# A change to a kernel

A Trainium2 kernel in raw Bass. Each change is traced through the code before it is run; then its result is given, and at the end why.

## The inputs

The reference program's inputs, by name, type and shape:

~~~text
L0_attn_x: float32 [16, 256, 128]
L0_attn_w: float32 [384, 128]
L0_attn_w_out: float32 [128, 128]
L0_ffn_Wqkv: float32 [6, 128, 3072]
L0_ffn_q_scale: float32 [6, 64]
L0_ffn_k_scale: float32 [6, 64]
L0_ffn_Wo: float32 [6, 1024, 128]
L0_ffn_ln_g: float32 [6, 128]
L0_ffn_ln_b: float32 [6, 128]
L0_ffn_W1: float32 [6, 128, 682]
L0_ffn_b1: float32 [6, 682]
L0_ffn_W2: float32 [6, 341, 128]
L0_ffn_b2: float32 [6, 128]
~~~

## The kernel

This version passes the check below. Parts that the changes do not touch are left out, as marked.

~~~python
from contextlib import ExitStack
import numpy as np
import concourse.bass as bass
from concourse import mybir
from concourse.alu_op_type import AluOpType as ALU
F32 = mybir.dt.float32
F32R = mybir.dt.float32r
BF16 = mybir.dt.bfloat16
I32 = mybir.dt.int32
ACT = mybir.ActivationFunctionType
AX = mybir.AxisListType
P = 128
NB, T, D = 16, 256, 128
NT = T // P
DEPTH, HEADS, DH, WIN = 6, 16, 64, 32
INNER = HEADS * DH
FF = int(D * 4 * 2 / 3)
FFB = [(0, 128), (128, 128), (256, FF - 256)]
LH = 8
NP8 = HEADS // 2
EPS_LN, EPS_L2SQ, EPS_K = 1e-5, 1e-24, 1e-6
RSQRT_SEED = float(0x5F3759DF)
NEWTON = 3
RSQ_STEPS = 3 + 3 * NEWTON
GRP = 2 * T
SLOTS = [
    ("A", "xs", 0), ("C", "wo", 0), ("C", "x1", 0), ("B", "qk", 0), ("A", "proj", 0), ("C", "mean", 0),
    ("A", "proj", 1), ("A", "proj", 2), ("B", "pt", 0), ("B", "qk", 1), ("B", "pv", 0), ("A", "proj", 3),
    ("C", "var", 0), ("A", "proj", 4), ("B", "pt", 1), ("B", "qk", 2), ("B", "pv", 1), ("B", "ot", 0),
    ("A", "proj", 5), ("A", "proj", 6), ("B", "pt", 2), ("B", "qk", 3), ("B", "pv", 2), ("B", "ot", 1),
    ("A", "proj", 7), ("A", "v", 0), ("A", "v", 1), ("B", "pt", 3), ("A", "v", 2), ("B", "pv", 3),
    ("B", "ot", 2), ("N", "rsqrt", 0), ("A", "v", 3), ("C", "ln", 0), ("A", "v", 4), ("B", "ot", 3), ("A", "v", 5),
    ("C", "w1", 0), ("A", "v", 6), ("C", "w1", 1), ("A", "v", 7), ("C", "w1", 2), ("A", "tr", 0), ("A", "tr", 1),
    ("C", "w2", 0), ("A", "tr", 2), ("A", "tr", 3), ("A", "tr", 4), ("A", "tr", 5), ("A", "tr", 6), ("A", "tr", 7),
]
PROJ_ORDER = [(k, n) for s, k, n in SLOTS if s == "A" and k in ("proj", "v")]
TRB_ORDER = [(k, n) for s, k, n in SLOTS if s == "B" and k in ("pt", "ot")]
class Count:
    def __init__(self, sem, per):
        self.sem, self.per = sem, per
    def at(self, batch, n):
        return batch * self.per + n
def build(nc, x_in, w_in, w_out_in, Wqkv, q_scale, k_scale, Wo, ln_g, ln_b, W1, b1, W2, b2,
          rotary, masks, ident_in, pick_in, gather_in, seg_in, out):
    ctx = ExitStack()
    with ctx:
        def sb(name, shape, dt=F32):
            return ctx.enter_context(nc.sbuf_tensor(name, shape, dt))
        def ps(name, shape, dt=F32):
            return ctx.enter_context(nc.psum_tensor(name, shape, dt))
        def sem(name):
            return ctx.enter_context(nc.semaphore(name))
        counts = []
        def per_batch(name, per):
            counts.append(Count(sem(name), per))
            return counts[-1]
        X = sb("X", [P, NB * T])
# ... lines 58 to 65 left out
        wo = sb("wo", [P, 8, D])
        w1 = sb("w1", [P, 2 * FF])
        w2 = sb("w2", [P, 3, D])
# ... lines 69 to 92 left out
        V = sb("V", [P, 4, 2, 4, 2, DH + 1])
        mx = sb("mx", [P, 2, 8])
        Pr = sb("Pr", [P, 2, 512])
        PT = sb("PT", [P, 2, 512])
        rs = sb("rs", [P, 2, 4])
        On = sb("On", [P, 2, 512])
        OT = sb("OT", [P, 8, T])
        xres = sb("xres", [P, T])
        x1 = sb("x1", [P, T])
# ... lines 102 to 167 left out
        rope_sum = per_batch("rope_sum", 8)
        rsq_step = per_batch("rsq_step", RSQ_STEPS)
        normed_p = per_batch("normed_p", 4)
        normed_v = per_batch("normed_v", 4)
# ... lines 172 to 192 left out
        c_h = per_batch("c_h", 3)
        c_x2 = per_batch("c_x2", 1)
        out_rows = out.rearrange("b (t p) c -> p (b t) c", p=P)
        block = ctx.enter_context(nc.Block())
        def pipeline(eng, body, conv_a=None, conv_c=None, loads=None):
            conv_a and conv_a(0)
            body(1, 0, True, False, False, 0)
            body(2, 1, True, True, False, None)
            conv_c and conv_c(0)
            with eng.Fori(0, DEPTH - 1) as l:
                loads and loads(l + 1)
                with eng.Fori(2, NB) as g:
                    body(l * NB + g + 1, g, True, True, True, None)
                conv_a and conv_a(l + 1)
                body(l * NB + NB + 1, 0, True, True, True, l + 1)
                body(l * NB + NB + 2, 1, True, True, True, None)
                conv_c and conv_c(l + 1)
            last = (DEPTH - 1) * NB
            with eng.Fori(2, NB) as g:
                body(last + g + 1, g, True, True, True, None)
            body(last + NB + 1, 0, False, True, True, None)
            body(last + NB + 2, 1, False, False, True, None)
        def run_slots(n, g, has_a, has_b, has_c, layer, steps):
            for stage, kind, i in SLOTS:
                step = steps.get((stage, kind))
                if step is None or not {"A": has_a, "B": has_b, "C": has_c, "N": True}[stage]:
                    continue
                batch = {"A": n, "B": n - 1, "C": n - 2, "N": n}[stage]
                if stage == "N":
                    step(n, has_a, has_c)
                elif stage == "A":
                    step(batch, i, layer)
                elif (stage, kind) == ("C", "ln"):
                    step(batch, n)
                else:
                    step(batch, i)
        def chunk(c):
            return (c // 2) % 2, c % 2, c // 4
        def heads8(ap):
            return ap.rearrange("p (h d) -> p h d", h=8)
        def halves(ap):
            return ap.rearrange("p (h a d) -> p h a d", h=8, a=2)
        def ring3(c):
            return RING3[c]
        def table(t, i):
            return rots[:, t, i, :].rearrange("p (a d) -> p a d", a=2).unsqueeze(1).broadcast_to([P, 8, 2, DH // 2])
        def normalise(eng, c):
            return eng.tensor_tensor(heads8(qn[:, c, :]), heads8(qn[:, c, :]),
                                     rinv[:, 8 * c:8 * c + 8].unsqueeze(2).broadcast_to([P, 8, DH]), ALU.mult)
        RING3 = [0, 1, 2, 0, 1, 2, 0, 1]
        UNIT = [(u // 2, u % 2) for u in range(4)]
        def even_odd(ap, e):
            return ap.rearrange("p j (w e q) -> p j w e q", w=2, e=2)[:, :, :, e, :]
        def hold(eng, held, s, value):
            eng.wait_ge(s, value)
            eng.sem_inc(held, 1)
        def bank_free(eng, a, n):
            kind, i = PROJ_ORDER[n - 2]
            s = raw_copied if kind == "proj" else v_copied
            eng.wait_ge(s.sem, s.at(a if n >= 2 else a - 1, i + 1))
        def window_view(n):
            a = xraw[:, 0:T].rearrange("p (w c) -> p w c", w=4)
            return bass.AP(a.tensor, a.offset, [list(a.ap[0]), [2 * WIN, 4], [WIN, n], [1, DH]])
        W_DMAS = 20
        W_THIRD = INNER
        @block.sync
        def _(sp):
# ... lines 260 to 269 left out
                def col(name, i, src, n=P):
                    sp.dma_start(vec_raw[0:n, i:i + 1], src).then_inc(w_in_sem, 16)
# ... lines 272 to 295 left out
            with sp.Fori(0, NB * T // GRP) as i:
                sp.wait_ge(la_pe.sem, la_pe.at(i, 3))
                sp.dma_start(la_x, X[:, bass.ds(i * GRP, GRP)]).then_inc(la_xin.sem, 16)
            sp.wait_ge(la_out.sem, la_out.at(NB * T // GRP, 1))
            sp.dma_start(out_rows, X1).then_inc(x1_saved, 16)
            sp.wait_ge(ln_cp, 16)
            def place(g):
                return bass.ds(g * T, T)
            def load_x(g):
                sp.dma_start(xraw[0:64, WIN:WIN + T], X[0:64, place(g)]).then_inc(x_loaded.sem, 16)
                sp.dma_start(xraw[64:P, WIN + 1:WIN + T], X[64:P, bass.ds(g * T, T - 1)]).then_inc(x_loaded.sem, 16)
            def body(n, g, has_a, has_b, has_c, layer):
                c = n - 2
                if has_b:
                    if has_c:
                        sp.wait_ge(c_x1.sem, c_x1.at(c, 1))
                    sp.dma_start(xres[:], X[:, place(wrap(g - 1))]).then_inc(xres_loaded.sem, 16)
                if has_a:
                    sp.wait_ge(xs_lo_done.sem, xs_lo_done.at(n, 1))
                    load_x(wrap(g + 1))
                if has_c:
                    sp.wait_ge(c_x2.sem, c_x2.at(c, 1))
                    sp.dma_start(X[:, place(wrap(g - 2))], x2[:]).then_inc(x_stored.sem, 16)
            def wrap(g):
                if isinstance(g, int):
                    return g % NB
                return (g + NB) % NB
            def loads(layer):
                hold(sp, sp_held, w_lo, 3 * layer)
                hold(sp, sp_held, w_c, layer)
                load_weights(layer)
            load_x(0)
            pipeline(sp, body, loads=loads)
            sp.wait_ge(x_stored.sem, x_stored.at(DEPTH * NB, 16))
            sp.wait_ge(x_loaded.sem, x_loaded.at(DEPTH * NB + 1, 32))
            sp.wait_ge(trA_full.sem, trA_full.at(DEPTH * NB, 8))
            sp.wait_ge(x1_saved, 16)
            sp.dma_start(X1, out_rows).then_inc(x1_back, 16)
# ... lines 334 to 339 left out
        def _(pe):
            pe.wait_ge(start, 1)
            pe.wait_ge(const_in, 3 * 16)
            def rows_to_X(first, norm_steps):
                for k in range(8):
                    pe.wait_ge(ln_step, first + norm_steps[k // 2])
                    if first or k >= 2:
                        pe.wait_ge(ln_cp, (8 if first else 0) + k - 1 if not (first and k < 2) else 8)
                    for t in range(4):
                        mm = pe.transpose(b_proj[k % 2][:, t * P:(t + 1) * P], ln_tmp[:, 4 * k + t, :], ident[:])
                    mm.then_inc(ln_tr, 1)
# ... lines 351 to 369 left out
                def vb(m):
                    if m == 0:
                        pe.wait_ge(la_act.sem, la_act.at(i, 3))
                    pe.wait_ge(la_kv.sem, la_kv.at(i - 1, m + 7) if m < 2 else la_kv.at(i, m - 1))
                    pe.matmul(bank[4 + m % 2][:], pick[:, m, :], la_v, start=True, stop=True).then_inc(la_vb.sem, 1)
# ... lines 375 to 388 left out
            def a_proj(a, c, layer):
# ... lines 390 to 400 left out
                pe.matmul(o, xs_hi[:, rows], wqkv_lo[:, cols], start=False, stop=False)
                pe.matmul(o, xs_lo[:, rows], wqkv_hi[:, cols], start=False, stop=True).then_inc(proj_full.sem, 1)
            def a_v(a, n8, layer):
                wp, mo = n8 // 2, n8 % 2
                n = PROJ_ORDER.index(("v", n8))
# ... lines 406 to 409 left out
                def wv(w):
                    return w[:, 2 * INNER:3 * INNER].rearrange("p (i m c) -> p i m c", i=4, m=2)[:, :, mo, :]
                o = b_proj[n % 2][:].rearrange("p (i c) -> p i c", i=4)
                pe.matmul(o, xw_hi[:, wp, keys], wv(wqkv_hi), start=True, stop=False)
                pe.matmul(o, xw_hi[:, wp, keys], wv(wqkv_lo), start=False, stop=False)
                pe.matmul(o, xw_lo[:, wp, keys], wv(wqkv_hi), start=False, stop=True).then_inc(proj_full.sem, 1)
            def a_tr(a, c, layer):
                s = (normed_p, normed_v)[c % 2]
                pe.wait_ge(s.sem, s.at(a, c // 2 + 1))
                pe.wait_ge(trA_copied.sem, trA_copied.at(a, c) if c else trA_copied.at(a - 1, 8))
                for j in range(4):
                    mm = pe.transpose(b_trA[:, j * P:(j + 1) * P], qn[:, c, j * P:(j + 1) * P], ident[:])
                mm.then_inc(trA_full.sem, 1)
            def b_qk(b, u):
                t, par = UNIT[u]
                if u == 0:
                    pe.wait_ge(trA_copied.sem, trA_copied.at(b, 8))
                pe.wait_ge(sim_shift.sem, sim_shift.at(b, u) if u else sim_shift.at(b - 1, 4))
                pe.matmul(b_sim[:], identb[:], maskb[:, 1 if t else 0, :].unsqueeze(1).broadcast_to([P, 8, 2 * WIN]),
                          start=True, stop=False, skip_group_check=True)
                for w in range(4):
                    for m in range(8):
                        slot = (m + w) % 2
                        col = (2 * (m // 2) + slot) * 2 * WIN
                        q0 = t * P + w * WIN
                        mm = pe.matmul(b_sim[w * WIN:(w + 1) * WIN, col:col + 2 * WIN],
                                       qT[64 * par:64 * par + 64, m, q0:q0 + WIN],
                                       kT[64 * par:64 * par + 64, m, q0:q0 + 2 * WIN],
                                       start=False, stop=w == 3 and m == 7, skip_group_check=True)
                mm.then_inc(sim_full.sem, 1)
            def b_pt(b, u):
                pe.wait_ge(p_ready.sem, p_ready.at(b, u + 1))
                trB_free(b, "pt", u)
                for j in range(4):
                    mm = pe.transpose(b_trB[:, j * P:(j + 1) * P], Pr[:, u % 2, j * P:(j + 1) * P], ident[:])
                mm.then_inc(trB_full.sem, 1)
            def trB_free(b, kind, u):
                at = TRB_ORDER.index((kind, u))
                k, n = TRB_ORDER[at - 1]
                batch = b if at else b - 1
                if k == "pt":
                    pe.wait_ge(pt_copied.sem, pt_copied.at(batch, n + 1))
                else:
                    pe.wait_ge(ot_copied.sem, ot_copied.at(batch, n + 1))
# ... lines 454 to 469 left out
            def b_ot(b, u):
                pe.wait_ge(on_done.sem, on_done.at(b, u + 1))
                trB_free(b, "ot", u)
                for j in range(4):
                    mm = pe.transpose(b_trB[:, j * P:(j + 1) * P], On[:, u % 2, j * P:(j + 1) * P], ident[:])
                mm.then_inc(trB_full.sem, 1)
            def c_wo(c, _):
                pe.wait_ge(ot_copied.sem, ot_copied.at(c, 4))
                pe.wait_ge(c_x2.sem, c_x2.at(c - 1, 1))
                for i in range(8):
                    mm = pe.matmul(b_c[:, 0:T], wo[:, i, :], OT[:, i, :], start=i == 0, stop=i == 7)
                mm.then_inc(c_full.sem, 1)
            def c_mean(c, _):
                pe.wait_ge(c_x1.sem, c_x1.at(c, 1))
                pe.wait_ge(c_xs.sem, c_xs.at(c, 1))
                pe.matmul(b_c[:, 0:T], mean_w[:], xsf[:], start=True, stop=True).then_inc(c_full.sem, 1)
            def c_var_(c, _):
                pe.wait_ge(c_d.sem, c_d.at(c, 1))
                pe.wait_ge(c_dsq.sem, c_dsq.at(c, 1))
                for t in range(NT):
                    mm = pe.matmul(b_c[:, t:t + 1], dsq[:, t * P:(t + 1) * P], mean_w[:, 0:1], start=True, stop=True)
                mm.then_inc(c_full.sem, 1)
            def c_ln_(c, n):
                pe.wait_ge(rsq_step.sem, rsq_step.at(n, RSQ_STEPS))
                for t in range(NT):
                    mm = pe.matmul(b_c[:, t * P:(t + 1) * P], rinv[:, 64 + t:65 + t].broadcast_to([P, P]), ident[:],
                                   start=True, stop=True)
                mm.then_inc(c_full.sem, 1)
            def c_w1(c, j):
                f0, n = FFB[j]
                if j == 0:
                    pe.wait_ge(c_ln.sem, c_ln.at(c, 2))
                else:
                    pe.wait_ge(c_h.sem, c_h.at(c, j))
                for part in range(2):
                    cols = slice(part * FF + f0, part * FF + f0 + n)
                    mm = pe.matmul(b_c[0:n, part * T:(part + 1) * T], w1[:, cols], xn[:], start=True, stop=True)
                mm.then_inc(c_full.sem, 1)
            def c_w2(c, _):
                pe.wait_ge(c_h.sem, c_h.at(c, 3))
                for j, (f0, n) in enumerate(FFB):
                    mm = pe.matmul(b_c[:, 0:T], w2[0:n, j, :], hm[0:n, j, :], start=j == 0, stop=j == 2)
                mm.then_inc(c_full.sem, 1)
            steps = {("A", "proj"): a_proj, ("A", "v"): a_v, ("A", "tr"): a_tr, ("B", "qk"): b_qk,
                     ("B", "pt"): b_pt, ("B", "pv"): b_pv, ("B", "ot"): b_ot, ("C", "wo"): c_wo,
                     ("C", "mean"): c_mean, ("C", "var"): c_var_, ("C", "ln"): c_ln_, ("C", "w1"): c_w1, ("C", "w2"): c_w2}
            def conv_c(layer):
                pe.wait_ge(w_c, layer + 1)
            pipeline(pe, lambda *z: run_slots(*z, steps), conv_c=conv_c)
            pe.wait_ge(x_stored.sem, x_stored.at(DEPTH * NB, 16))
            for k in range(8):
                if k >= 2:
                    pe.wait_ge(fin_add, k - 1)
                for t in range(4):
                    i = 4 * k + t
# ... lines 525 to 527 left out
        def _(act):
            act.wait_ge(start, 1)
            def row_norm(first, marks):
                for k in range(4):
                    act.wait_ge(ln_step, first + LN_SUB[k])
                    act.activation(ln_sq[k % 2], ln_tmp[:, 8 * k:8 * k + 8, :], ACT.Square).then_inc(ln_sqd, 1)
                for k in range(8):
                    act.wait_ge(ln_tr, (8 if first else 0) + k + 1)
                    act.activation(X[:, k * 512:(k + 1) * 512], b_proj[k % 2][:], ACT.Copy).then_inc(ln_cp, 1)
            row_norm(0, None)
# ... lines 538 to 546 left out
                act.wait_ge(la_vb.sem, la_vb.at(i - 1, 8))
                act.activation(la_v, bank[2][:], ACT.Copy).then_inc(la_act.sem, 1)
                act.wait_ge(la_ym.sem, la_ym.at(i, 8))
                act.wait_ge(la_pe.sem, la_pe.at(i - 1, 6))
                act.activation(la_y, obank[:, 0, :], ACT.Copy).then_inc(la_act.sem, 1)
            row_norm(LN_ALL, None)
            def a_xs(a, _, layer):
                act.wait_ge(x_loaded.sem, x_loaded.at(a, 32))
                act.wait_ge(proj_full.sem, proj_full.at(a - 1, 16))
                act.activation(xs_hi[:], xraw[:, WIN:WIN + T], ACT.Copy)
                act.activation(xw_hi[:, :, 0:P].rearrange("p w (a c) -> p w a c", a=2), window_view(2), ACT.Copy)
                act.activation(xw_hi[:, :, P:3 * DH], xraw[:, 0:T].rearrange("p (w c) -> p w c", w=4), ACT.Copy).then_inc(xs_hi_done.sem, 1)
            def a_proj(a, c, layer):
                n = PROJ_ORDER.index(("proj", c))
                act.wait_ge(proj_full.sem, proj_full.at(a, n + 1))
                before = (a, c - 3) if c >= 3 else (a - 1, c + 5)
                act.wait_ge(roped.sem, roped.at(before[0], before[1] + 1))
                act.wait_ge(ropes_done.sem, ropes_done.at(before[0], before[1] + 1))
                act.wait_ge(squared.sem, squared.at(before[0], before[1] + 1))
                act.activation(qraw[:, ring3(c), :], b_proj[n % 2][:], ACT.Copy).then_inc(raw_copied.sem, 1)
                act.wait_ge(raw_copied.sem, raw_copied.at(a, c + 1))
                act.wait_ge(ss_done.sem, ss_done.at(a, c - 1) if c >= 2 else ss_done.at(a - 1, c + 7))
                act.activation(sq[:, c % 2, :], qraw[:, ring3(c), :], ACT.Square).then_inc(squared.sem, 1)
            def a_v(a, n8, layer):
                wp, mo = n8 // 2, n8 % 2
                n = PROJ_ORDER.index(("v", n8))
                act.wait_ge(proj_full.sem, proj_full.at(a, n + 1))
                act.wait_ge(o_full.sem, o_full.at(a - 1, 2 if wp < 2 else 4))
                act.activation(V[:, wp, mo, :, :, 0:DH], b_proj[n % 2][:].rearrange("p (i r c) -> p i r c", i=4, r=2),
                               ACT.Copy).then_inc(v_copied.sem, 1)
            def a_tr(a, c, layer):
                kind, hh, t = chunk(c)
                act.wait_ge(trA_full.sem, trA_full.at(a, c + 1))
                if c == 0:
                    act.wait_ge(sim_full.sem, sim_full.at(a - 1, 4))
                pad = WIN if kind else 0
                dst = (kT if kind else qT)[:, 4 * hh:4 * hh + 4, pad + t * P:pad + (t + 1) * P]
                act.activation(dst, b_trA[:].rearrange("p (j q) -> p j q", j=4), ACT.Copy).then_inc(trA_copied.sem, 1)
            def b_qk(b, u):
                act.wait_ge(sim_shift.sem, sim_shift.at(b, u + 1))
                act.activation(Pr[:, u % 2, :], Pr[:, u % 2, :], ACT.Exp, scale=8.0).then_inc(p_ready.sem, 1)
            def b_pt(b, u):
                act.wait_ge(trB_full.sem, trB_full.at(b, TRB_ORDER.index(("pt", u)) + 1))
                act.wait_ge(o_full.sem, o_full.at(b, u - 1) if u >= 2 else o_full.at(b - 1, u + 3))
                act.activation(PT[:, u % 2, :], b_trB[:], ACT.Copy).then_inc(pt_copied.sem, 1)
            def b_ot(b, u):
                t, par = UNIT[u]
                act.wait_ge(trB_full.sem, trB_full.at(b, TRB_ORDER.index(("ot", u)) + 1))
                if u == 0:
                    act.wait_ge(c_full.sem, c_full.at(b - 1, 1))
                src = b_trB[:].rearrange("p (j q) -> p j q", j=4)
                dst = OT[:, 4 * par:4 * par + 4, t * P:(t + 1) * P]
                act.activation(even_odd(dst, 0), even_odd(src, 0), ACT.Copy)
                act.activation(even_odd(dst, 1)[0:64], even_odd(src, 1)[64:P], ACT.Copy)
                act.activation(even_odd(dst, 1)[64:P], even_odd(src, 1)[0:64], ACT.Copy).then_inc(ot_copied.sem, 1)
            def c_x1_(c, _):
                act.wait_ge(c_x1.sem, c_x1.at(c, 1))
                act.activation(xsf[0:64, :], x1[0:64, :], ACT.Copy)
                act.activation(xsf[64:P, 1:T], x1[64:P, 0:T - 1], ACT.Copy).then_inc(c_xs.sem, 1)
            def c_mean(c, _):
                act.wait_ge(c_d.sem, c_d.at(c, 1))
                act.activation(dsq[:], dlt[:], ACT.Square).then_inc(c_dsq.sem, 1)
            def c_w1(c, j):
                f0, n = FFB[j]
                act.wait_ge(c_full.sem, c_full.at(c, 5 + j))
                act.wait_ge(c_h.sem, c_h.at(c, j - 1) if j >= 2 else c_h.at(c - 1, 3))
                act.activation(gel[0:n, j % 2, :], b_c[0:n, T:2 * T], ACT.Gelu, bias=vec[0:n, 6 + j:7 + j]).then_inc(c_gelu.sem, 1)
            steps = {("A", "xs"): a_xs, ("A", "proj"): a_proj, ("A", "v"): a_v, ("A", "tr"): a_tr, ("B", "qk"): b_qk,
                     ("B", "pt"): b_pt, ("B", "ot"): b_ot, ("C", "x1"): c_x1_, ("C", "mean"): c_mean,
                     ("C", "w1"): c_w1}
            def conv_a(layer):
                act.wait_ge(w_in_sem, (layer + 1) * (W_DMAS * 16))
                act.wait_ge(proj_full.sem, proj_full.at(layer * NB, 16))
                for k in range(3):
                    cols = slice(k * W_THIRD, (k + 1) * W_THIRD)
                    act.activation(wqkv_hi[:, cols], wqkv_raw[:, cols], ACT.Copy).then_inc(w_hi, 1)
            def conv_c(layer):
                act.wait_ge(c_x2.sem, c_x2.at(layer * NB, 1))
                f2 = FFB[2][1]
                act.activation(wo[:], wo_raw[:], ACT.Copy)
                act.activation(w1[:], w1_raw[:], ACT.Copy)
                act.activation(w2[:, 0:2, :], w2_raw[:, 0:2, :], ACT.Copy)
                act.activation(w2[0:f2, 2, :], w2_raw[0:f2, 2, :], ACT.Copy)
                act.activation(vec[:, 0:5], vec_raw[:, 0:5], ACT.Copy)
                act.activation(vec[0:f2, 5:6], vec_raw[0:f2, 5:6], ACT.Copy)
                act.activation(vec[:, 6:8], vec_raw[:, 6:8], ACT.Copy)
                act.activation(vec[0:f2, 8:9], vec_raw[0:f2, 8:9], ACT.Copy).then_inc(w_c, 1)
                act.wait_ge(w_c, layer + 1)
            pipeline(act, lambda *z: run_slots(*z, steps), conv_a, conv_c)
        @block.gpsimd
        def _(pool):
            pool.wait_ge(start, 1)
            with pool.Fori(1, NB * T // GRP + 1) as i:
                for m in range(LH):
                    pool.wait_ge(la_sc.sem, la_sc.at(i, m + 1))
                    pool.wait_ge(la_ym.sem, la_ym.at(i, m - 1) if m >= 2 else la_ym.at(i - 1, m + 7))
                    pool.tensor_tensor(Pr[:, m % 2, :], PT[:, m % 2, :], la_qn, ALU.mult).then_inc(la_z.sem, 1)
            def a_proj(a, c, layer):
                if layer is not None and c == 0:
                    pool.wait_ge(w_lo, 3 * layer + 1)
                pool.wait_ge(raw_copied.sem, raw_copied.at(a, c + 1))
                if c:
                    pool.wait_ge(rope_sum.sem, rope_sum.at(a, c))
                kind, hh, t = chunk(c)
                pool.tensor_tensor(halves(ropes[:, c % 2, :]), halves(qraw[:, ring3(c), :])[:, :, ::-1, :],
                                   table(t, 2 * kind + 1), ALU.mult).then_inc(ropes_done.sem, 1)
                pool.wait_ge(ropes_done.sem, ropes_done.at(a, c + 1))
                pool.wait_ge(roped.sem, roped.at(a, c + 1))
                pool.wait_ge(trA_full.sem, trA_full.at(a - 1, c + 1))
                pool.tensor_tensor(qn[:, c, :], ropec[:, c % 2, :], ropes[:, c % 2, :], ALU.add).then_inc(rope_sum.sem, 1)
            def rsqrt_(n, has_a, has_c):
                if has_a:
                    pool.wait_ge(rsq_step.sem, rsq_step.at(n, RSQ_STEPS))
                    pool.wait_ge(rope_sum.sem, rope_sum.at(n, 8))
                    for c in range(0, 8, 2):
                        normalise(pool, c).then_inc(normed_p.sem, 1)
            steps = {("A", "proj"): a_proj, ("N", "rsqrt"): rsqrt_}
            pool.wait_ge(x1_saved, 16)
            pipeline(pool, lambda *z: run_slots(*z, steps))
        @block.vector
        def _(dve):
            dve.wait_ge(start, 1)
            dve.wait_ge(const_in, 3 * 16)
            dve.tensor_copy(identb[:], ident[:])
            dve.tensor_copy(maskb[:], mask_f[:])
# ... lines 672 to 676 left out
            def link(ins):
                n_ln[0] += 1
                ins.then_inc(ln_step, 1)
                dve.wait_ge(ln_step, n_ln[0])
            def rsqrt(step, wait, src, seed, tmp, dst):
                step(dve.tensor_scalar(seed, src.bitcast(I32), 1, None, ALU.logical_shift_right))
                wait()
                step(dve.tensor_scalar(dst.bitcast(I32), seed, -1.0, RSQRT_SEED, ALU.mult, ALU.add))
                for _ in range(NEWTON):
                    wait()
                    step(dve.scalar_tensor_tensor(tmp, dst, -0.5, dst, ALU.mult, ALU.mult))
                    wait()
                    step(dve.tensor_tensor(tmp, tmp, src, ALU.mult))
                    wait()
                    step(dve.scalar_tensor_tensor(dst, tmp, 1.5, dst, ALU.add, ALU.mult))
            def row_norm(first):
                for k in range(4):
                    t8 = slice(8 * k, 8 * k + 8)
                    s, v, r = (st[:, j, 0:8] for j in range(3))
                    i_ = rsq_i[:, 0:8]
                    if not first:
                        dve.wait_ge(x_in_sem, 16 * (k + 1))
                    elif k == 0:
                        dve.wait_ge(la_out.sem, la_out.at(NB * T // GRP, 1))
                    link(dve.tensor_reduce(s, X1[:, t8, :], AX.X, ALU.add))
                    link(dve.tensor_scalar(s, s, -1.0 / D, None, ALU.mult))
                    link(dve.tensor_tensor(ln_tmp[:, t8, :], X1[:, t8, :], s.unsqueeze(2).broadcast_to([P, 8, D]), ALU.add))
                    dve.wait_ge(ln_sqd, (4 if first else 0) + k + 1)
                    link(dve.tensor_reduce(v, ln_sq[k % 2], AX.X, ALU.add))
                    link(dve.tensor_scalar(v, v, 1.0 / D, EPS_LN, ALU.mult, ALU.add))
                    rsqrt(link, lambda: None, v, i_, s, r)
                    link(dve.tensor_tensor(ln_tmp[:, t8, :], ln_tmp[:, t8, :], r.unsqueeze(2).broadcast_to([P, 8, D]), ALU.mult))
# ... lines 709 to 711 left out
            with dve.Fori(1, NB * T // GRP + 1) as i:
                q3 = la_q.rearrange("p (h l) -> p h l", l=LH)
                m64, s64 = st[:, 0, :], st[:, 1, :]
                def own(n):
                    dve.wait_ge(la_step.sem, la_step.at(i, n))
# ... lines 717 to 728 left out
                dve.wait_ge(la_act.sem, la_act.at(i, 2))
                dve.tensor_scalar(la_k, la_k, EPS_K, None, ALU.add).then_inc(la_step.sem, 1)
                own(6)
                dve.tensor_tensor_scan(la_kn, la_seg, la_k, 0.0, ALU.mult, ALU.add).then_inc(la_step.sem, 1)
# ... lines 733 to 738 left out
                for m in range(LH):
                    dve.wait_ge(la_vb.sem, la_vb.at(i, m + 1))
                    dve.tensor_tensor(On[:, m % 2, :], bank[4 + m % 2][:], la_k, ALU.mult).then_inc(la_kv.sem, 1)
                    dve.wait_ge(la_kv.sem, la_kv.at(i, m + 1))
                    dve.wait_ge(la_z.sem, la_z.at(i, m - 1) if m >= 2 else la_z.at(i - 1, m + 7))
                    dve.tensor_tensor_scan(PT[:, m % 2, :], la_seg, On[:, m % 2, :], 0.0, ALU.mult, ALU.add).then_inc(la_sc.sem, 1)
                dve.wait_ge(la_pe.sem, la_pe.at(i, 6))
                rows = X1[:, bass.ds((i - 1) * 4, 4), :]
                dve.tensor_tensor(rows, rows, obank[:, 1, :].rearrange("p (t c) -> p t c", c=D), ALU.add).then_inc(la_out.sem, 1)
            row_norm(1)
            dve.wait_ge(ln_tr, 16)
            dve.memset(kT[:, :, 0:WIN], 0.0)
            dve.memset(V[:, :, :, :, :, DH:DH + 1], 1.0).then_inc(setup, 1)
            def a_xs(a, _, layer):
                dve.wait_ge(xs_hi_done.sem, xs_hi_done.at(a, 1))
                dve.tensor_tensor(xs_lo[:], xraw[:, WIN:WIN + T], xs_hi[:].bitcast(F32), ALU.subtract)
                dve.tensor_tensor(xw_lo[:, :, 0:P].rearrange("p w (a c) -> p w a c", a=2), window_view(2),
                                  xw_hi[:, :, 0:P].bitcast(F32).rearrange("p w (a c) -> p w a c", a=2), ALU.subtract)
                dve.tensor_tensor(xw_lo[:, :, P:3 * DH], xraw[:, 0:T].rearrange("p (w c) -> p w c", w=4),
                                  xw_hi[:, :, P:3 * DH].bitcast(F32), ALU.subtract).then_inc(xs_lo_done.sem, 1)
            def a_proj(a, c, layer):
                kind, hh, t = chunk(c)
                dve.wait_ge(raw_copied.sem, raw_copied.at(a, c + 1))
                dve.wait_ge(rope_sum.sem, rope_sum.at(a, c - 1) if c >= 2 else rope_sum.at(a - 1, c + 7))
                dve.tensor_tensor(halves(ropec[:, c % 2, :]), halves(qraw[:, ring3(c), :]), table(t, 2 * kind),
                                  ALU.mult).then_inc(roped.sem, 1)
                if c:
                    sum_squares(a, c - 1)
            def sum_squares(a, c):
                dve.wait_ge(squared.sem, squared.at(a, c + 1))
                if c == 0:
                    dve.wait_ge(rsq_step.sem, rsq_step.at(a - 1, RSQ_STEPS))
                dve.tensor_reduce(ss[:, 8 * c:8 * c + 8], heads8(sq[:, c % 2, :]), AX.X, ALU.add).then_inc(ss_done.sem, 1)
            def rsqrt_(n, has_a, has_c):
                k = [0]
                def step(ins):
                    k[0] += 1
                    ins.then_inc(rsq_step.sem, 1)
                def wait():
                    dve.wait_ge(rsq_step.sem, rsq_step.at(n, k[0]))
                if has_a:
                    sum_squares(n, 7)
                    dve.wait_ge(ss_done.sem, ss_done.at(n, 8))
                    dve.wait_ge(normed_p.sem, normed_p.at(n - 1, 4))
                    dve.wait_ge(normed_v.sem, normed_v.at(n - 1, 4))
                if has_c:
                    dve.wait_ge(c_var.sem, c_var.at(n - 2, 1))
                    dve.wait_ge(c_full.sem, c_full.at(n - 3, 4))
                else:
                    dve.wait_ge(rsq_step.sem, rsq_step.at(n - 1, RSQ_STEPS))
                step(dve.tensor_scalar(ss[:], ss[:], EPS_L2SQ, None, ALU.max))
                wait()
                rsqrt(step, wait, ss[:], rsq_i[:], rsq_t[:], rinv[:])
                assert k[0] == RSQ_STEPS
                if has_a:
                    wait()
                    dve.wait_ge(rope_sum.sem, rope_sum.at(n, 8))
                    for c in range(1, 8, 2):
                        normalise(dve, c).then_inc(normed_v.sem, 1)
            def b_qk(b, u):
                dve.wait_ge(sim_full.sem, sim_full.at(b, u + 1))
                s3 = heads8(b_sim[:])
                dve.tensor_reduce(mx[:, u % 2, :], s3, AX.X, ALU.max).then_inc(max_done.sem, 1)
                dve.wait_ge(max_done.sem, max_done.at(b, u + 1))
                dve.wait_ge(trB_full.sem, trB_full.at(b, TRB_ORDER.index(("pt", u - 2)) + 1) if u >= 2
                            else trB_full.at(b - 1, TRB_ORDER.index(("pt", u + 2)) + 1))
                dve.tensor_tensor(heads8(Pr[:, u % 2, :]), s3, mx[:, u % 2, :].unsqueeze(2).broadcast_to([P, 8, 2 * WIN]),
                                  ALU.subtract).then_inc(sim_shift.sem, 1)
            def b_pv(b, u):
                dve.wait_ge(o_full.sem, o_full.at(b, u + 1))
                o4 = obank[:, :, 0:4 * 65].rearrange("p s (j c) -> p s j c", j=4)
                dve.reciprocal(rs[:], o4[:, :, :, DH]).then_inc(rs_done.sem, 1)
                dve.wait_ge(rs_done.sem, rs_done.at(b, u + 1))
                dve.wait_ge(trB_full.sem, trB_full.at(b, TRB_ORDER.index(("ot", u - 2)) + 1) if u >= 2
                            else trB_full.at(b - 1, TRB_ORDER.index(("ot", u + 2)) + 1))
                dve.tensor_tensor(On[:, u % 2, :].rearrange("p (j s c) -> p s j c", j=4, s=2), o4[:, :, :, 0:DH],
                                  rs[:].unsqueeze(3).broadcast_to([P, 2, 4, DH]), ALU.mult).then_inc(on_done.sem, 1)
            def c_x1_(c, _):
                dve.wait_ge(c_full.sem, c_full.at(c, 1))
                dve.wait_ge(xres_loaded.sem, xres_loaded.at(c, 16))
                dve.wait_ge(c_x2.sem, c_x2.at(c - 1, 1))
                dve.tensor_tensor(x1[:], b_c[:, 0:T], xres[:], ALU.add).then_inc(c_x1.sem, 1)
            def c_mean(c, _):
                dve.wait_ge(c_full.sem, c_full.at(c, 2))
                dve.tensor_tensor(dlt[:], xsf[:], b_c[:, 0:T], ALU.subtract).then_inc(c_d.sem, 1)
            def c_var_(c, _):
                dve.wait_ge(c_full.sem, c_full.at(c, 3))
                dve.wait_ge(rsq_step.sem, rsq_step.at(c + 1, RSQ_STEPS))
                dve.tensor_scalar(ss[:, 64:64 + NT], b_c[:, 0:NT], EPS_LN, None, ALU.add).then_inc(c_var.sem, 1)
            def c_ln_(c, n):
                dve.wait_ge(c_full.sem, c_full.at(c, 4))
                dve.tensor_tensor(lnt[:], dlt[:], b_c[:, 0:T], ALU.mult).then_inc(c_ln.sem, 1)
                dve.wait_ge(c_ln.sem, c_ln.at(c, 1))
                dve.tensor_scalar(xn[:], lnt[:], vec[:, 0:1], vec[:, 1:2], ALU.mult, ALU.add).then_inc(c_ln.sem, 1)
            def c_w1(c, j):
                f0, n = FFB[j]
                dve.wait_ge(c_gelu.sem, c_gelu.at(c, j + 1))
                dve.scalar_tensor_tensor(hm[0:n, j, :], b_c[0:n, 0:T], vec[0:n, 3 + j:4 + j], gel[0:n, j % 2, :],
                                         ALU.add, ALU.mult).then_inc(c_h.sem, 1)
            def c_w2(c, _):
                dve.wait_ge(c_full.sem, c_full.at(c, 8))
                dve.wait_ge(x_stored.sem, x_stored.at(c - 1, 16))
                dve.scalar_tensor_tensor(x2[:], b_c[:, 0:T], vec[:, 2:3], x1[:], ALU.add, ALU.add).then_inc(c_x2.sem, 1)
            steps = {("A", "xs"): a_xs, ("A", "proj"): a_proj, ("N", "rsqrt"): rsqrt_, ("B", "qk"): b_qk,
                     ("B", "pv"): b_pv, ("C", "x1"): c_x1_, ("C", "mean"): c_mean,
                     ("C", "var"): c_var_, ("C", "ln"): c_ln_, ("C", "w1"): c_w1, ("C", "w2"): c_w2}
            def conv_a(layer):
                dve.wait_ge(w_in_sem, (layer + 1) * (W_DMAS * 16))
                dve.wait_ge(ropes_done.sem, ropes_done.at(layer * NB, 8))
                dve.wait_ge(roped.sem, roped.at(layer * NB, 8))
                for kind in range(2):
                    sc = qks_raw[:, kind, :]
                    sw = sc.rearrange("p (a d) -> p a d", a=2)[:, ::-1, :].unsqueeze(1).broadcast_to([P, NT, 2, DH // 2])
                    dve.tensor_tensor(rots[:, :, 2 * kind, :], rot[:, :, 2 * kind, :], sc.unsqueeze(1).broadcast_to([P, NT, DH]), ALU.mult)
                    dve.tensor_tensor(rots[:, :, 2 * kind + 1, :].rearrange("p t (a d) -> p t a d", a=2),
                                      rot[:, :, 2 * kind + 1, :].rearrange("p t (a d) -> p t a d", a=2), sw, ALU.mult)
                for k in range(3):
                    cols = slice(k * W_THIRD, (k + 1) * W_THIRD)
                    dve.wait_ge(w_hi, 3 * layer + k + 1)
                    dve.wait_ge(proj_full.sem, proj_full.at(layer * NB, 16))
                    dve.tensor_tensor(wqkv_lo[:, cols], wqkv_raw[:, cols], wqkv_hi[:, cols].bitcast(F32), ALU.subtract).then_inc(w_lo, 1)
                dve.wait_ge(w_lo, 3 * layer + 1)
            def conv_c(layer):
                dve.wait_ge(w_c, layer + 1)
            pipeline(dve, lambda *z: run_slots(*z, steps), conv_a, conv_c)
            dve.wait_ge(x1_back, 16)
            for k in range(8):
                dve.wait_ge(fin_tr, k + 1)
                rows = X1[:, 4 * k:4 * k + 4, :]
                dve.tensor_tensor(rows, rows, b_proj[k % 2][:].rearrange("p (t c) -> p t c", c=D), ALU.add).then_inc(fin_add, 1)
LN_PER = 5 + (2 + 3 * NEWTON) + 1
LN_ALL = 4 * LN_PER
LN_SUB = [LN_PER * k + 3 for k in range(4)]
LN_DONE = [LN_PER * (k + 1) for k in range(4)]
# ... lines 873 to 902 left out
_INS = ["L0_attn_x", "L0_attn_w", "L0_attn_w_out", "L0_ffn_Wqkv", "L0_ffn_q_scale", "L0_ffn_k_scale", "L0_ffn_Wo",
        "L0_ffn_ln_g", "L0_ffn_ln_b", "L0_ffn_W1", "L0_ffn_b1", "L0_ffn_W2", "L0_ffn_b2"]
def kernel(**inputs):
# ... lines 906 to 909 left out
    for name, a in [(n, inputs[n]) for n in _INS] + list(shape_constants().items()):
        a = np.ascontiguousarray(a)
        arrays[name] = a
        args.append(nc.dram_tensor(name, a.shape, mybir.dt.from_np(a.dtype), kind="ExternalInput").ap())
    args.append(nc.dram_tensor("out", (NB, T, D), F32, kind="ExternalOutput").ap())
# ... lines 915 to 918 left out
~~~

## The check

Each version is built for the chip and then run in the instruction-level simulator with its race detector on. The run must end, and the outputs must be finite and agree with the reference within bounds. A version can fail by a data race, a semaphore race, a deadlock, NaN or inf, wrong values, a read of memory that it has not written, or a refusal by the build. The simulator fills memory that was never written with NaN and refuses most reads of bytes that still belong to an earlier tile.

## Change 1, to the kernel above

~~~diff
--- before.py
+++ after.py
@@ -23,18 +23,44 @@
 NEWTON = 3
 RSQ_STEPS = 3 + 3 * NEWTON
 GRP = 2 * T
-SLOTS = [
-    ("A", "xs", 0), ("C", "wo", 0), ("C", "x1", 0), ("B", "qk", 0), ("A", "proj", 0), ("C", "mean", 0),
-    ("A", "proj", 1), ("A", "proj", 2), ("B", "pt", 0), ("B", "qk", 1), ("B", "pv", 0), ("A", "proj", 3),
-    ("C", "var", 0), ("A", "proj", 4), ("B", "pt", 1), ("B", "qk", 2), ("B", "pv", 1), ("B", "ot", 0),
-    ("A", "proj", 5), ("A", "proj", 6), ("B", "pt", 2), ("B", "qk", 3), ("B", "pv", 2), ("B", "ot", 1),
-    ("A", "proj", 7), ("A", "v", 0), ("A", "v", 1), ("B", "pt", 3), ("A", "v", 2), ("B", "pv", 3),
-    ("B", "ot", 2), ("N", "rsqrt", 0), ("A", "v", 3), ("C", "ln", 0), ("A", "v", 4), ("B", "ot", 3), ("A", "v", 5),
-    ("C", "w1", 0), ("A", "v", 6), ("C", "w1", 1), ("A", "v", 7), ("C", "w1", 2), ("A", "tr", 0), ("A", "tr", 1),
-    ("C", "w2", 0), ("A", "tr", 2), ("A", "tr", 3), ("A", "tr", 4), ("A", "tr", 5), ("A", "tr", 6), ("A", "tr", 7),
-]
-PROJ_ORDER = [(k, n) for s, k, n in SLOTS if s == "A" and k in ("proj", "v")]
-TRB_ORDER = [(k, n) for s, k, n in SLOTS if s == "B" and k in ("pt", "ot")]
+PERIOD = 40.0
+PLAN = {
+    "xs": [0.0],
+    "proj": [0.5, 3.3, 6.1, 8.9, 11.7, 14.5, 17.3, 20.1],
+    "sums": [0.5, 3.3, 6.1, 8.9, 11.7, 14.5, 17.3, 20.1],
+    "rsqrt": [23.0],
+    "norm": [27.5, 27.5, 28.7, 28.7, 29.9, 29.9, 31.1, 31.1],
+    "v": [20.5, 22.9, 24.0, 25.5, 33.5, 34.5, 35.5, 36.5],
+    "tr": [30.5, 31.8, 33.1, 34.4, 35.7, 37.0, 38.3, 39.6],
+    "qk": [43.0, 51.0, 59.0, 67.0],
+    "pt": [47.0, 55.0, 63.0, 71.0],
+    "pv": [49.3, 57.3, 65.3, 73.3],
+    "ot": [52.5, 60.5, 68.5, 76.5],
+    "wo": [80.0],
+    "x1": [84.0],
+    "mean": [85.5],
+    "var": [88.0],
+    "ln": [106.5],
+    "w1": [109.0, 111.0, 113.0],
+    "w2": [115.0],
+}
+BEHIND = {
+    "pe": {},
+    "act": {"proj": 0.8, "v": 0.8, "tr": 0.6, "qk": 3.2, "pt": 0.6, "ot": 0.6, "x1": 0.5, "mean": 1.0, "w1": 1.0},
+    "dve": {"proj": 1.5, "sums": 2.5, "qk": 1.8, "pv": 1.8, "x1": 0.0, "mean": 0.5, "var": 0.5, "ln": 0.6, "w1": 1.8, "w2": 1.3},
+    "pool": {"proj": 1.5},
+}
+def order(engine, parts=None):
+    at = []
+    for kind, places in PLAN.items():
+        for i, place in enumerate(places):
+            place += BEHIND[engine].get(kind, 0.0)
+            at.append((place % PERIOD, kind, i, int(place // PERIOD)))
+    return [(kind, i, lag) for _, kind, i, lag in sorted(at)]
+def fills(*kinds):
+    return [(k, i) for _, k, i in sorted((at, k, i) for k in kinds for i, at in enumerate(PLAN[k]))]
+PROJ_ORDER = fills("proj", "v")
+TRB_ORDER = fills("pt", "ot")
 class Count:
     def __init__(self, sem, per):
         self.sem, self.per = sem, per
@@ -196,36 +222,36 @@
         block = ctx.enter_context(nc.Block())
         def pipeline(eng, body, conv_a=None, conv_c=None, loads=None):
             conv_a and conv_a(0)
-            body(1, 0, True, False, False, 0)
-            body(2, 1, True, True, False, None)
+            body(1, 0, (0,), 0)
+            body(2, 1, (0, 1), None)
             conv_c and conv_c(0)
             with eng.Fori(0, DEPTH - 1) as l:
                 loads and loads(l + 1)
                 with eng.Fori(2, NB) as g:
-                    body(l * NB + g + 1, g, True, True, True, None)
+                    body(l * NB + g + 1, g, (0, 1, 2), None)
                 conv_a and conv_a(l + 1)
-                body(l * NB + NB + 1, 0, True, True, True, l + 1)
-                body(l * NB + NB + 2, 1, True, True, True, None)
+                body(l * NB + NB + 1, 0, (0, 1, 2), l + 1)
+                body(l * NB + NB + 2, 1, (0, 1, 2), None)
                 conv_c and conv_c(l + 1)
             last = (DEPTH - 1) * NB
             with eng.Fori(2, NB) as g:
-                body(last + g + 1, g, True, True, True, None)
-            body(last + NB + 1, 0, False, True, True, None)
-            body(last + NB + 2, 1, False, False, True, None)
-        def run_slots(n, g, has_a, has_b, has_c, layer, steps):
-            for stage, kind, i in SLOTS:
-                step = steps.get((stage, kind))
-                if step is None or not {"A": has_a, "B": has_b, "C": has_c, "N": True}[stage]:
+                body(last + g + 1, g, (0, 1, 2), None)
+            body(last + NB + 1, 0, (1, 2), None)
+            body(last + NB + 2, 1, (2,), None)
+        def run_slots(engine, n, g, lags, layer, steps):
+            for kind, i, lag in order(engine):
+                step = steps.get(kind)
+                if step is None:
                     continue
-                batch = {"A": n, "B": n - 1, "C": n - 2, "N": n}[stage]
-                if stage == "N":
-                    step(n, has_a, has_c)
-                elif stage == "A":
-                    step(batch, i, layer)
-                elif (stage, kind) == ("C", "ln"):
-                    step(batch, n)
-                else:
-                    step(batch, i)
+                if kind == "rsqrt":
+                    step(n, 0 in lags, 2 in lags)
+                elif lag in lags:
+                    if kind in ("proj", "v"):
+                        step(n - lag, i, layer)
+                    elif kind == "ln":
+                        step(n - lag, n)
+                    else:
+                        step(n - lag, i)
         def chunk(c):
             return (c // 2) % 2, c % 2, c // 4
         def heads8(ap):
@@ -304,8 +330,9 @@
             def load_x(g):
                 sp.dma_start(xraw[0:64, WIN:WIN + T], X[0:64, place(g)]).then_inc(x_loaded.sem, 16)
                 sp.dma_start(xraw[64:P, WIN + 1:WIN + T], X[64:P, bass.ds(g * T, T - 1)]).then_inc(x_loaded.sem, 16)
-            def body(n, g, has_a, has_b, has_c, layer):
+            def body(n, g, lags, layer):
                 c = n - 2
+                has_a, has_b, has_c = (lag in lags for lag in (0, 1, 2))
                 if has_b:
                     if has_c:
                         sp.wait_ge(c_x1.sem, c_x1.at(c, 1))
@@ -413,7 +440,7 @@
                 pe.matmul(o, xw_hi[:, wp, keys], wv(wqkv_hi), start=True, stop=False)
                 pe.matmul(o, xw_hi[:, wp, keys], wv(wqkv_lo), start=False, stop=False)
                 pe.matmul(o, xw_lo[:, wp, keys], wv(wqkv_hi), start=False, stop=True).then_inc(proj_full.sem, 1)
-            def a_tr(a, c, layer):
+            def a_tr(a, c):
                 s = (normed_p, normed_v)[c % 2]
                 pe.wait_ge(s.sem, s.at(a, c // 2 + 1))
                 pe.wait_ge(trA_copied.sem, trA_copied.at(a, c) if c else trA_copied.at(a - 1, 8))
@@ -510,12 +537,12 @@
                 for j, (f0, n) in enumerate(FFB):
                     mm = pe.matmul(b_c[:, 0:T], w2[0:n, j, :], hm[0:n, j, :], start=j == 0, stop=j == 2)
                 mm.then_inc(c_full.sem, 1)
-            steps = {("A", "proj"): a_proj, ("A", "v"): a_v, ("A", "tr"): a_tr, ("B", "qk"): b_qk,
-                     ("B", "pt"): b_pt, ("B", "pv"): b_pv, ("B", "ot"): b_ot, ("C", "wo"): c_wo,
-                     ("C", "mean"): c_mean, ("C", "var"): c_var_, ("C", "ln"): c_ln_, ("C", "w1"): c_w1, ("C", "w2"): c_w2}
+            steps = {"proj": a_proj, "v": a_v, "tr": a_tr, "qk": b_qk,
+                     "pt": b_pt, "pv": b_pv, "ot": b_ot, "wo": c_wo,
+                     "mean": c_mean, "var": c_var_, "ln": c_ln_, "w1": c_w1, "w2": c_w2}
             def conv_c(layer):
                 pe.wait_ge(w_c, layer + 1)
-            pipeline(pe, lambda *z: run_slots(*z, steps), conv_c=conv_c)
+            pipeline(pe, lambda *z: run_slots("pe", *z, steps), conv_c=conv_c)
             pe.wait_ge(x_stored.sem, x_stored.at(DEPTH * NB, 16))
             for k in range(8):
                 if k >= 2:
@@ -550,7 +577,7 @@
                 act.wait_ge(la_pe.sem, la_pe.at(i - 1, 6))
                 act.activation(la_y, obank[:, 0, :], ACT.Copy).then_inc(la_act.sem, 1)
             row_norm(LN_ALL, None)
-            def a_xs(a, _, layer):
+            def a_xs(a, _):
                 act.wait_ge(x_loaded.sem, x_loaded.at(a, 32))
                 act.wait_ge(proj_full.sem, proj_full.at(a - 1, 16))
                 act.activation(xs_hi[:], xraw[:, WIN:WIN + T], ACT.Copy)
@@ -574,7 +601,7 @@
                 act.wait_ge(o_full.sem, o_full.at(a - 1, 2 if wp < 2 else 4))
                 act.activation(V[:, wp, mo, :, :, 0:DH], b_proj[n % 2][:].rearrange("p (i r c) -> p i r c", i=4, r=2),
                                ACT.Copy).then_inc(v_copied.sem, 1)
-            def a_tr(a, c, layer):
+            def a_tr(a, c):
                 kind, hh, t = chunk(c)
                 act.wait_ge(trA_full.sem, trA_full.at(a, c + 1))
                 if c == 0:
@@ -611,9 +638,9 @@
                 act.wait_ge(c_full.sem, c_full.at(c, 5 + j))
                 act.wait_ge(c_h.sem, c_h.at(c, j - 1) if j >= 2 else c_h.at(c - 1, 3))
                 act.activation(gel[0:n, j % 2, :], b_c[0:n, T:2 * T], ACT.Gelu, bias=vec[0:n, 6 + j:7 + j]).then_inc(c_gelu.sem, 1)
-            steps = {("A", "xs"): a_xs, ("A", "proj"): a_proj, ("A", "v"): a_v, ("A", "tr"): a_tr, ("B", "qk"): b_qk,
-                     ("B", "pt"): b_pt, ("B", "ot"): b_ot, ("C", "x1"): c_x1_, ("C", "mean"): c_mean,
-                     ("C", "w1"): c_w1}
+            steps = {"xs": a_xs, "proj": a_proj, "v": a_v, "tr": a_tr, "qk": b_qk,
+                     "pt": b_pt, "ot": b_ot, "x1": c_x1_, "mean": c_mean,
+                     "w1": c_w1}
             def conv_a(layer):
                 act.wait_ge(w_in_sem, (layer + 1) * (W_DMAS * 16))
                 act.wait_ge(proj_full.sem, proj_full.at(layer * NB, 16))
@@ -632,7 +659,7 @@
                 act.activation(vec[:, 6:8], vec_raw[:, 6:8], ACT.Copy)
                 act.activation(vec[0:f2, 8:9], vec_raw[0:f2, 8:9], ACT.Copy).then_inc(w_c, 1)
                 act.wait_ge(w_c, layer + 1)
-            pipeline(act, lambda *z: run_slots(*z, steps), conv_a, conv_c)
+            pipeline(act, lambda *z: run_slots("act", *z, steps), conv_a, conv_c)
         @block.gpsimd
         def _(pool):
             pool.wait_ge(start, 1)
@@ -654,15 +681,14 @@
                 pool.wait_ge(roped.sem, roped.at(a, c + 1))
                 pool.wait_ge(trA_full.sem, trA_full.at(a - 1, c + 1))
                 pool.tensor_tensor(qn[:, c, :], ropec[:, c % 2, :], ropes[:, c % 2, :], ALU.add).then_inc(rope_sum.sem, 1)
-            def rsqrt_(n, has_a, has_c):
-                if has_a:
-                    pool.wait_ge(rsq_step.sem, rsq_step.at(n, RSQ_STEPS))
-                    pool.wait_ge(rope_sum.sem, rope_sum.at(n, 8))
-                    for c in range(0, 8, 2):
-                        normalise(pool, c).then_inc(normed_p.sem, 1)
-            steps = {("A", "proj"): a_proj, ("N", "rsqrt"): rsqrt_}
+            def a_norm(a, c):
+                if c % 2 == 0:
+                    pool.wait_ge(rsq_step.sem, rsq_step.at(a, RSQ_STEPS))
+                    pool.wait_ge(rope_sum.sem, rope_sum.at(a, c + 1))
+                    normalise(pool, c).then_inc(normed_p.sem, 1)
+            steps = {"proj": a_proj, "norm": a_norm}
             pool.wait_ge(x1_saved, 16)
-            pipeline(pool, lambda *z: run_slots(*z, steps))
+            pipeline(pool, lambda *z: run_slots("pool", *z, steps))
         @block.vector
         def _(dve):
             dve.wait_ge(start, 1)
@@ -749,7 +775,7 @@
             dve.wait_ge(ln_tr, 16)
             dve.memset(kT[:, :, 0:WIN], 0.0)
             dve.memset(V[:, :, :, :, :, DH:DH + 1], 1.0).then_inc(setup, 1)
-            def a_xs(a, _, layer):
+            def a_xs(a, _):
                 dve.wait_ge(xs_hi_done.sem, xs_hi_done.at(a, 1))
                 dve.tensor_tensor(xs_lo[:], xraw[:, WIN:WIN + T], xs_hi[:].bitcast(F32), ALU.subtract)
                 dve.tensor_tensor(xw_lo[:, :, 0:P].rearrange("p w (a c) -> p w a c", a=2), window_view(2),
@@ -762,8 +788,6 @@
                 dve.wait_ge(rope_sum.sem, rope_sum.at(a, c - 1) if c >= 2 else rope_sum.at(a - 1, c + 7))
                 dve.tensor_tensor(halves(ropec[:, c % 2, :]), halves(qraw[:, ring3(c), :]), table(t, 2 * kind),
                                   ALU.mult).then_inc(roped.sem, 1)
-                if c:
-                    sum_squares(a, c - 1)
             def sum_squares(a, c):
                 dve.wait_ge(squared.sem, squared.at(a, c + 1))
                 if c == 0:
@@ -777,7 +801,6 @@
                 def wait():
                     dve.wait_ge(rsq_step.sem, rsq_step.at(n, k[0]))
                 if has_a:
-                    sum_squares(n, 7)
                     dve.wait_ge(ss_done.sem, ss_done.at(n, 8))
                     dve.wait_ge(normed_p.sem, normed_p.at(n - 1, 4))
                     dve.wait_ge(normed_v.sem, normed_v.at(n - 1, 4))
@@ -790,11 +813,11 @@
                 wait()
                 rsqrt(step, wait, ss[:], rsq_i[:], rsq_t[:], rinv[:])
                 assert k[0] == RSQ_STEPS
-                if has_a:
-                    wait()
-                    dve.wait_ge(rope_sum.sem, rope_sum.at(n, 8))
-                    for c in range(1, 8, 2):
-                        normalise(dve, c).then_inc(normed_v.sem, 1)
+            def a_norm(a, c):
+                if c % 2:
+                    dve.wait_ge(rsq_step.sem, rsq_step.at(a, RSQ_STEPS))
+                    dve.wait_ge(rope_sum.sem, rope_sum.at(a, c + 1))
+                    normalise(dve, c).then_inc(normed_v.sem, 1)
             def b_qk(b, u):
                 dve.wait_ge(sim_full.sem, sim_full.at(b, u + 1))
                 s3 = heads8(b_sim[:])
@@ -839,9 +862,9 @@
                 dve.wait_ge(c_full.sem, c_full.at(c, 8))
                 dve.wait_ge(x_stored.sem, x_stored.at(c - 1, 16))
                 dve.scalar_tensor_tensor(x2[:], b_c[:, 0:T], vec[:, 2:3], x1[:], ALU.add, ALU.add).then_inc(c_x2.sem, 1)
-            steps = {("A", "xs"): a_xs, ("A", "proj"): a_proj, ("N", "rsqrt"): rsqrt_, ("B", "qk"): b_qk,
-                     ("B", "pv"): b_pv, ("C", "x1"): c_x1_, ("C", "mean"): c_mean,
-                     ("C", "var"): c_var_, ("C", "ln"): c_ln_, ("C", "w1"): c_w1, ("C", "w2"): c_w2}
+            steps = {"xs": a_xs, "proj": a_proj, "sums": sum_squares, "rsqrt": rsqrt_, "norm": a_norm, "qk": b_qk,
+                     "pv": b_pv, "x1": c_x1_, "mean": c_mean,
+                     "var": c_var_, "ln": c_ln_, "w1": c_w1, "w2": c_w2}
             def conv_a(layer):
                 dve.wait_ge(w_in_sem, (layer + 1) * (W_DMAS * 16))
                 dve.wait_ge(ropes_done.sem, ropes_done.at(layer * NB, 8))
@@ -860,7 +883,7 @@
                 dve.wait_ge(w_lo, 3 * layer + 1)
             def conv_c(layer):
                 dve.wait_ge(w_c, layer + 1)
-            pipeline(dve, lambda *z: run_slots(*z, steps), conv_a, conv_c)
+            pipeline(dve, lambda *z: run_slots("dve", *z, steps), conv_a, conv_c)
             dve.wait_ge(x1_back, 16)
             for k in range(8):
                 dve.wait_ge(fin_tr, k + 1)
~~~

### Trace

1. Hunks in order.
- SLOTS becomes PLAN, BEHIND, `order(engine)` and `fills`. Each engine gets its own step order, with lag = place // 40. PROJ_ORDER (banks `b_proj[n % 2]`, `proj_full`) and TRB_ORDER (`b_trB`, `trB_full`) are rebuilt.
- `pipeline` and `run_slots` pass `lags` in place of three flags; the batch is `n - lag`.
- The SP `body` derives has_a/b/c from `lags`; its waits are unchanged.
- PE and ACT: signatures of `a_tr`, `a_xs`, and the step keys.
- Pool: `rsqrt_` becomes `a_norm` (even chunks of `qn`, `normed_p`), waiting `rope_sum.at(a, c + 1)` in place of 8.
- DVE: `sum_squares` becomes the "sums" step (`ss`, `ss_done`); `a_norm` takes the odd chunks (`normed_v`).

2. Lags and the two fill orders. The latest place of the A steps is tr7: ACT 39.6+0.6 = 40.2, which gives place 0.2 and lag 1. ACT `a_tr(·,7)` therefore runs at the head of the next body with batch n-1. B stays in 43..77.1 (lag 1), C in 80..116.3 (lag 2). PROJ_ORDER is proj0..7, then v0..7, as before. TRB_ORDER by place: pt0 47, ot0 52.5, pt1 55, ot1 60.5, pt2, ot2, pt3, ot3; it was pt0, pt1, ot0, pt2, and so on. PE issues in the same order at 7, 12.5, 15, 20.5, 23, 28.5, 31, 36.5.

3. Per-engine orders (place mod 40).
- PE: wo 0, proj0 0.5, qk0 3, proj1 3.3, mean 5.5, proj2 6.1, pt0 7, var 8, proj3 8.9, pv0 9.3, qk1 11, ... proj7 20.1, ot1/v0 20.5, v1 22.9, pt2 23, v2 24, pv2 25.3, v3 25.5, ln 26.5, qk3 27, ot2 28.5, w1_0 29, tr0 30.5, pt3/w1_1 31, tr1 31.8, w1_2 33, tr2 33.1, pv3 33.3, v4 33.5.
- ACT: xs 0, tr7(n-1) 0.2, proj0 1.3, proj1 4.1, x1 4.5, qk0 6.2, ... v0 21.3, qk2 22.2, pt2 23.6, v1 23.7, v2 24.8, v3 26.3, ot2 29.1, w1_0 30, qk3 30.2, tr0 31.1, pt3 31.6.
- DVE: xs 0, proj0 2, sums0 3, x1 4, proj1/qk0 4.8, ... sums7 22.6, rsqrt 23, ln and pv2 27.1, norm1 27.5, norm3 28.7, qk3 28.8.

4. The moved tr7: does it close a cycle? ACT xs(n) waits `x_loaded` and `proj_full.at(a - 1, 16)`, both due in the earlier body. PE qk0 waits `trA_copied.at(b, 8)`, which ACT gives at 0.2 after `trA_full` 8 from PE in body n-1. Across a layer, ACT `conv_a` sits before tr7; it waits `w_in_sem` and `proj_full.at(layer * NB, 16)`, neither of which needs tr7. In the tail, body last+NB+1 has lag 1, so the final tr7 is issued. In body 1 lag 1 is absent, so no batch-0 copy exists. The count stays 8 per batch.

5. DMA semaphore `x_loaded`. SP issues `load_x(g+1)` after `xs_lo_done.at(n, 1)`, which follows ACT's wait at `x_loaded.at(n, 32)` through `xs_hi_done`. No ambiguity is added.

6. V overwrite. ACT `a_v(a, n8)` waits `o_full.at(a - 1, 2 if wp < 2 else 4)`. v0..v3 have wp 0,1 and need pv1 (PE 17.3), earlier than ACT 21.3. v4..v7 need pv3 (PE 33.3); ACT v4 is at 34.3. pv3 needs pt3 copied (ACT 31.6). PE v2 at 24 waits on v0 copied via `bank_free`; ACT 21.3 supplies it. No cycle forms. The lines of `b_pv` are left out.

7. `b_trB` ring. `trB_free` waits for the copy of the previous entry of TRB_ORDER: ot0 waits pt0 copied, pt1 (PE 15) waits `ot_copied` 1 (ACT 13.1). ACT ot0 waits `c_full.at(b - 1, 1)`, the wo at PE 0. `c_wo` waits `ot_copied.at(c, 4)` from ACT 37.1 of the body before. DVE's waits index TRB_ORDER by name and follow the new order.

8. `b_sim`. PE qk(u) waits `sim_shift.at(b, u)`; DVE reads after `sim_full`. Pr slot u%2 is rewritten after `trB_full` of pt(u-2). The `sim_shift` and `sim_full` waits do not depend on the fill order. ACT tr0 writes `qT` after `sim_full.at(a - 1, 4)`, PE qk3 at 27; later tr follow in ACT's FIFO, tr7 included.

9. `b_c` and `x1`. c_full counts wo 1, mean 2, var 3, ln 4, w1 5..7, w2 8; PE keeps this order. Each writer waits for the previous readers: `c_x1`, `c_d`, then ln waits `rsq_step.at(n, RSQ_STEPS)`, which follows `c_var.at(n - 2, 1)`. ACT writes `xsf` after `c_x1.at(c, 1)`, and DVE's x1 follows `c_x2.at(c - 1, 1)`. ACT `dsq` follows `c_d`. `dlt` is rewritten in mean(c) after `c_full.at(c, 2)`, chained from `c_x2.at(c - 1, 1)`. All are semaphore chains and stay closed.

10. `ss` and `rinv`. sums0 waits `rsq_step.at(a - 1, RSQ_STEPS)`. `rsqrt_` waits `ss_done.at(n, 8)` (sums7 at 22.6 precedes 23), both `normed_*` of n-1, `c_var` (DVE 8.5) and `c_full.at(n - 3, 4)`. ACT proj c waits `ss_done.at(a, c - 1)`: proj2 at 6.9 needs sums0 at 3.0. sums c waits `squared`, from ACT at place +0.8, before +2.5. The ordering holds.

11. The removed `wait()` in `rsqrt_` reappears as `rsq_step.at(a, RSQ_STEPS)` in each `a_norm`. In bodies without lag 0 it never existed. Of `qn`, `normalise` touches only `qn[:, c, :]`, written by the add that makes `rope_sum` c+1, so the lower threshold covers the chunk, also across Q7 cores. `normed_p`, `normed_v` still count 4 in chunk order, matching `s.at(a, c // 2 + 1)`.

12. `qraw`, `ropec`, `ropes`. ACT waits `roped`, `ropes_done`, `squared` of chunk c-3 or (a-1, c+5). Pool `ropes[:, c % 2]` for c=0 has no wait; the previous reader is the add for chunk 6, and the Pool norm of chunk 6 waited `rope_sum.at(a-1, 7)`, exactly that add. For c=1 it waits `rope_sum.at(a, 1)`, which covers chunk 7. The old wait on 8 is thus not needed.

13. `qn` chunk 7: Pool writes after `trA_full.at(a - 1, 8)`, PE's read. `b_trA`: tr0(a) waits `trA_copied.at(a - 1, 8)`, met at 0.2.

14. `obank`, `rs`, `mx`. DVE pv(u) writes `rs` after the multiply of pv(u-1) read it; PE pv(u) must wait on that for the bank, in lines left out. If PE pv(u) waits `on_done` u, pv3 (33.3) needs DVE pv2 (27.1). DVE pv2 precedes qk3 and needs only PE pv2 at 25.3 and ot0.

15. Layer edges. SP `loads(l+1)` holds on `w_lo`, `w_c`; the first-use waits in PE `a_proj` and `a_v` are left out, and `layer` still reaches proj and v. `conv_c` on ACT waits `c_x2.at(layer * NB, 1)`, from DVE w2 at 36.3 of body l*NB+NB+2. The ties at 27.1 and 31.0 involve no mutual need: DVE ln needs PE 26.5, PE w1_1 needs DVE w1_0 at 30.8.

16. Weighing. No printed wait points forward into a cycle, and each removed wait has a replacement. The riskiest new access is ACT's late copy of `b_trA` into `kT`, guarded by `trA_copied.at(b, 8)` and `trA_copied.at(a - 1, 8)`. The remaining doubt lies in the unseen `b_pv`, `a_proj` and `a_v` lines. The forecast is a pass.

Verdict before the run: it passes the check (chance of passing: 77 in 100).

### Result

The version passed the check.

## Why change 1 passed

A near version deadlocked:

~~~text
DeadlockException: Deadlock detected!
simulate(): machine quiescent with 7 timeline(s) still parked — deadlock:
  Core 0: DVE waits for PE, PE waits for DVE.
  The program has branches, so an instruction said to be still to come may never run.
  Core 0: DVE is stuck at I-6706 (TensorTensor, kernel.py:846): c_full (Sem160) is 9 and must be >= 10. PE I-1228 (Matmult, kernel.py:506) adds 1 on each pass of its loop, and PE is stuck in that loop at I-1241; 47 more instructions would add to it.
[cut]
~~~

From that version to this one (the hunks that bear on the fault; 4 others are left out):

~~~diff
--- before.py
+++ after.py
@@ -37,7 +38,7 @@
     "ot": [52.5, 60.5, 68.5, 76.5],
     "wo": [80.0],
-    "x1": [80.5],
-    "mean": [82.5],
-    "var": [86.0],
+    "x1": [84.0],
+    "mean": [85.5],
+    "var": [88.0],
     "ln": [106.5],
     "w1": [109.0, 111.0, 113.0],
@@ -46,7 +47,7 @@
 BEHIND = {
     "pe": {},
-    "act": {"proj": 0.8, "v": 0.8, "tr": 0.6, "qk": 3.2, "pt": 0.6, "ot": 0.6, "x1": 4.5, "mean": 1.5, "w1": 1.0},
-    "dve": {"proj": 1.5, "sums": 2.5, "qk": 1.8, "pv": 1.8, "x1": 4.0, "mean": 1.0, "var": 0.5, "ln": 0.6, "w1": 1.8, "w2": 1.3},
-    "pool": {"proj": 1.5, "normalise": 3.5},
+    "act": {"proj": 0.8, "v": 0.8, "tr": 0.6, "qk": 3.2, "pt": 0.6, "ot": 0.6, "x1": 0.5, "mean": 1.0, "w1": 1.0},
+    "dve": {"proj": 1.5, "sums": 2.5, "qk": 1.8, "pv": 1.8, "x1": 0.0, "mean": 0.5, "var": 0.5, "ln": 0.6, "w1": 1.8, "w2": 1.3},
+    "pool": {"proj": 1.5},
 }
 def order(engine, parts=None):
~~~

Each engine issues its steps in the order of `place % PERIOD` and blocks at every `wait_ge`. The rule comes from the code: a step must not stand in its engine's stream ahead of a step that its wait depends on. The chain that the near version broke is x1 → mean. PE's `c_mean` waits on `c_x1.at(c, 1)` (DVE x1) and `c_xs.at(c, 1)` (ACT x1). DVE's `c_mean` waits on `c_full.at(c, 2)`, which that PE matmul raises.

With `"x1": [84.0]`, `"mean": [85.5]` and the new BEHIND values, the places are DVE x1 4.0, ACT x1 4.5, PE mean 5.5, DVE mean 6.0, ACT mean 6.5. Every producer comes first.

The near version put DVE mean at 82.5 + 1.0, place 3.5, ahead of DVE x1 at 80.5 + 4.0, place 4.5. `c_full` counts 8 per batch, so `c_full.at(1, 2)` is 10. The message shows DVE at a TensorTensor with `c_full` at 9, needing 10, and "DVE waits for PE, PE waits for DVE". The cut message does not show PE's wait, but the code closes the cycle: the PE step that raises `c_full` to 10 is `c_mean`, and its first wait, `c_x1.at(c, 1)`, needs DVE x1, which stood behind the stuck DVE mean. ACT had the same inversion, mean 4.0 before x1 5.0, which the printed message does not name. On the chip: not run.

The trace in hindsight. Step 3's orders carried the forecast, but the deciding pair was never tested: its DVE and ACT lists omit mean (6.0, 6.5), step 9 checked these waits as data guards rather than for stream order, and step 16 named the late tr7 copy as the riskiest place. One false phrase, step 12: "for c=0 has no wait"; it waits on `raw_copied.at(a, c + 1)` and lacks only the `rope_sum` wait. Steps 6, 14 and 15 rested on left-out lines (the `bank_free` call, PE's `b_pv`, first-use weight waits). The pass settles those doubts for the simulator only.

To carry over. When each engine's order comes from a shared place plus a per-engine offset, add the offsets and check, for every pair of steps on one engine in the same body linked through another engine's semaphore, that the producer still sorts before the waiter.
